# A change to a kernel

A Trainium2 kernel in raw Bass. Each change is traced through the code before it is run; then its result is given, and at the end why.

## The inputs

From the reference program:

~~~python
kernel_name = 'mk_perceiver_d1_seqx_r8_0be8db'
~~~

The reference program's inputs, by name, type and shape:

~~~text
x: float32 [1, 64, 512]
ctx_4096: float32 [1, 6272, 512]
L0_xattn_Wq: float32 [512, 4096]
L0_xattn_bq: float32 [4096]
L0_xattn_Wkv: float32 [512, 2048]
L0_xattn_bkv: float32 [2048]
L0_xattn_Wo: float32 [4096, 512]
L0_xattn_bo: float32 [512]
L0_attn_codes_attn: int32 [4, 512, 512]
L0_attn_scales_attn: float32 [4, 512, 8]
L0_attn_codes_gu: int32 [2, 1792, 512]
L0_attn_scales_gu: float32 [2, 1792, 8]
L0_attn_codes_down: int32 [512, 1792]
L0_attn_scales_down: float32 [512, 28]
L0_attn_lora_A_h: float32 [6, 16, 512]
L0_attn_lora_A_down: float32 [16, 1792]
L0_attn_lora_B_attn: float32 [4, 512, 16]
L0_attn_lora_B_gu: float32 [2, 1792, 16]
L0_attn_lora_B_down: float32 [512, 16]
L0_ffn_W_base: float32 [512, 512]
L0_ffn_b_base: float32 [512]
L0_ffn_enc0: float32 [32, 512]
L0_ffn_enc1: float32 [8, 512]
L0_ffn_coefs0: float32 [3, 512, 32]
L0_ffn_coefs1: float32 [3, 512, 8]
L0_ffn_mask0: bool [3, 512, 32]
L0_ffn_mask1: bool [3, 512, 8]
~~~

## The kernel

This version passes the check below. Parts that the changes do not touch are left out, as marked.

~~~python
from contextlib import ExitStack
import numpy as np
import concourse.bass as bass
from concourse import mybir
ALU = mybir.AluOpType
ACT = mybir.ActivationFunctionType
AX_X = mybir.AxisListType.X
F32 = mybir.dt.float32
F32R = mybir.dt.float32r
I32 = mybir.dt.int32
U16 = mybir.dt.uint16
U8 = mybir.dt.uint8
BF16 = mybir.dt.bfloat16
P = 128
HID = 512
KT = HID // P
TOK = 64
KEYS = 6272
D = 128
NKV = 8
G = 4
NH = NKV * G
ROWS = G * TOK
RT = ROWS // P
CT = 7
CHUNK = CT * P
NCH = KEYS // CHUNK
HALF = CHUNK // 2
SCALE = float(1.0 / np.sqrt(D))
FFN = 1792
FT = FFN // P
RANK = 16
R0, R1, NEXP = 32, 8, 3
RR = R0 + R1
QBLK = 64
NF4 = [-1.0, -0.6961928009986877, -0.5250730514526367, -0.39491748809814453, -0.28444138169288635,
       -0.18477343022823334, -0.09105003625154495, 0.0, 0.07958029955625534, 0.16093020141124725,
       0.24611230194568634, 0.33791524171829224, 0.44070982933044434, 0.5626170039176941,
       0.7229568362236023, 1.0]
TW = 512
def lines_above():
    return [(NF4[p + 1] - NF4[p], NF4[p] - (NF4[p + 1] - NF4[p]) * p) for p in (8, 10, 12, 14)]
def lines_below():
    slopes = [NF4[p] - NF4[p + 1] for p in (0, 2, 4)] + [(NF4[5] - NF4[7]) / 2.0]
    return [(a, -NF4[p] - a * p) for a, p in zip(slopes, (0, 2, 4, 6))]
LINES = lines_above() + lines_below()
ATT_TILES = 4 * KT
GU_COLS = 2 * FFN // TW
GU_TILES = KT * GU_COLS
NT = ATT_TILES + GU_TILES + FT
EXTRA = NT - NCH * NKV
PIECE = CHUNK // 4
PIECES = KT * (CHUNK // PIECE)
PT_TILES = 4
PLACES = 5
FIRST_WQ_PIECE = 5
# ... lines 57 to 66 stand in the diff
def split_matmuls(nc, out, hi, lo, rhi, rlo, start=True, stop=True):
    nc.tensor.matmul(out, hi, rhi, start=start, stop=False)
    nc.tensor.matmul(out, hi, rlo, start=False, stop=False)
    return nc.tensor.matmul(out, lo, rhi, start=False, stop=stop)
def wait_apart(eng, sem, value, passed):
    eng.wait_ge(sem, value)
    eng.sem_inc(passed, 1)
def perceiver_block(nc, x, ctx_t, wq, bq, wkv, bk, bv, wo, bo, codes, scales, lora_a, lora_a_down, lora_b,
                    lora_b_down, w_base, b_base, enc, coefs, mask, fourier, ident_in, out):
    with ExitStack() as top:
        def sem(name):
            return top.enter_context(nc.semaphore(name))
        where = {}
        def sb(stack, name, shape, dt):
            handle = stack.enter_context(nc.sbuf_tensor(name, shape, dt))
            where[name] = nc.sbuf_base - 4 * int(np.prod(shape[1:]))
            return handle
        def psum(stack, name, shape):
            return stack.enter_context(nc.psum_tensor(name, shape, F32))
        weights = nc.dram_tensor("expanded_weights", [NT - EXTRA, P, TW], F32).ap()
        ident = sb(top, "ident", [P, P], F32)
        acc = sb(top, "acc", [P, NKV, RT, D], F32)
        denom = sb(top, "denom", [P, NKV, RT], F32)
        mins = sb(top, "mins", [P, NKV, RT, 4], F32)
        bv_sb = sb(top, "bv_sb", [P, NKV], F32)
        phase1 = ExitStack()
        wkv_hi = sb(phase1, "wkv_hi", [P, KT, 2 * NKV * D], F32R)
        wkv_lo = sb(phase1, "wkv_lo", [P, KT, 2 * NKV * D], F32R)
        q_hi = sb(phase1, "q_hi", [P, NKV, ROWS], F32R)
        q_lo = sb(phase1, "q_lo", [P, NKV, ROWS], F32R)
        bk_sb = sb(phase1, "bk_sb", [P, NKV], F32)
        even_hi = sb(phase1, "ctx_even_hi", [P, KT, CHUNK], F32R)
        even_lo = sb(phase1, "ctx_even_lo", [P, KT, CHUNK], F32R)
        whole(nc, ctx_t, x, wq, bq, wkv, bk, bv, codes, scales, weights, wo, bo, lora_a, lora_a_down, lora_b, lora_b_down,
              w_base, b_base, enc, coefs, mask, fourier, ident_in, out, ident, acc, denom, mins, bk_sb, bv_sb, wkv_hi,
              wkv_lo, q_hi, q_lo, even_hi, even_lo, where, sem, sb, psum)
        phase1.close()
def whole(nc, ctx_t, x, wq, bq, wkv, bk, bv, codes, scales, weights, wo, bo, lora_a, lora_a_down, lora_b, lora_b_down,
          w_base, b_base, enc, coefs, mask, fourier, ident_in, out, ident, acc, denom, mins, bk_sb, bv_sb, wkv_hi,
          wkv_lo, q_hi, q_lo, even_hi, even_lo, where, sem, sb, psum):
    with ExitStack() as st:
        ctx_st = sb(st, "ctx_st", [P, PIECE], F32)
        ctx_hi = [even_hi, sb(st, "ctx_odd_hi", [P, KT, CHUNK], F32R)]
        ctx_lo = [even_lo, sb(st, "ctx_odd_lo", [P, KT, CHUNK], F32R)]
        v_hi = sb(st, "v_hi", [P, CT, 2 * D], F32R)
# ... lines 112 to 114 left out
        probs = sb(st, "probs", [P, RT, CHUNK], F32)
        pt_hi = sb(st, "pt_hi", [P, PT_TILES, ROWS], F32R)
        pt_lo = sb(st, "pt_lo", [P, PT_TILES, ROWS], F32R)
        probs_r = sb(st, "probs_r", [P, RT, CHUNK], F32R)
        ident_r = sb(st, "ident_r", [P, P], F32R)
        o_t = sb(st, "o_t", [P, ROWS], F32)
        small = sb(st, "drop_and_offsets", [P, RT + 4], F32)
        drop, offsets = small[:, 0:RT], small[:, RT:RT + 4]
        alpha = sb(st, "alpha", [P, 4, RT], F32)
        rowsum = sb(st, "rowsum", [P, 4, RT], F32)
# ... lines 125 to 137 left out
        alpha_ready, exp_ready, denom_scaled = sem("alpha_ready"), sem("exp_ready"), sem("denom_scaled")
        pt_psum, pt_rounded, pt_split = sem("pt_psum"), sem("pt_rounded"), sem("pt_split")
        o_psum, o_out, ot_psum, ot_added = sem("o_psum"), sem("o_out"), sem("ot_psum"), sem("ot_added")
# ... lines 141 to 145 left out
        probs_moved, ident_r_in = sem("probs_moved"), sem("ident_r_in")
        NB = NCH * NKV
# ... lines 148 to 182 left out
        RING_ODD = 6
# ... lines 184 to 187 left out
        GU_FIRST = ATT_TILES
# ... lines 189 to 197 left out
        def over(name, shape, place, skip=0):
            return nc.alloc_sbuf_tensor_at(name, shape, F32, offset=where[place] + skip)
# ... lines 200 to 206 left out
        x_in_sb = over("x_in_sb", [TOK, HID], "probs")
        xhat = over("xhat0", [TOK, HID], "probs", 4 * HID)
        stats0 = over("stats0", [TOK, 6], "probs", 8 * HID)
        mv0 = over("mv0", [TOK, 4], "probs", 8 * HID + 32)
# ... lines 211 to 218 left out
        def place_in_turn(place, tensors):
            got, skip = [], 0
            for name, shape in tensors:
                got.append(over(name, shape, place, skip))
# ... lines 223 to 238 left out
        bb_sb, lb_d, e_d, w_four, z2t = place_in_turn("probs", (
# ... lines 240 to 254 left out
        q_psum, q_out, q_turned, q_biased = sem("q_psum"), sem("q_out"), sem("q_turned"), sem("q_biased")
# ... lines 256 to 275 left out
        def tile_quarters(n):
# ... lines 277 to 279 left out
            pair, which = divmod(m - RING_ODD, 4)
            slab = ring_hi if which % 2 == 0 else ring_lo
            first = (which // 2 * NKV + 2 * pair) * D
            return slab[:, :, first:first + 2 * D]
        def last_use(m):
            if m < RING_ODD:
                return v_use(NCH - 2, NKV - 2, CT - 1)
            pair, which = divmod(m - RING_ODD, 4)
            if which < 2:
                return k_use(NCH - 1, 2 * pair, 1)
            return v_use(NCH - 1, 2 * pair, CT - 1)
# ... lines 291 to 294 left out
        def tile_number(n, j):
            tile = 2 * n - NH - (KT if n > FOUR[-1] else 0)
            pair, k = divmod((tile - GU_FIRST) // 2, KT)
            if tile >= GU_FIRST and pair < GU_PAIRS:
                return GU_FIRST + 2 * KT * pair + KT * j + k
# ... lines 300 to 309 left out
        def wkv_piece(slab, w):
            if w == 0 or w == SECOND_KEY:
                return slab[:, :, (w // NKV) * D:(w // NKV + 1) * D]
            first = (w % 2 * NKV + w // 2 * 2) * D
            return slab[:, :, first:first + 2 * D]
        def wkv_turn(w):
            return 2 if w == SECOND_KEY else w if w < 2 else w + 1
        FIRST_PARTS = ((0, 0, 1), (0, 1, 1), (1, 0, 2), (2, 0, 1), (2, 1, 1), (3, 0, 1), (3, 1, 1))
        FIRST_DONE = ((1, 2), (3, 3), (4, 5), (6, 7))
        def place_of(k):
            return 2 * (k % 2) + k // 2
        TURNS = ("z", "a", "y", "z2")
        def step(name):
            if name not in names:
                names[name] = sem(name)
            return names[name]
        block = st.enter_context(nc.Block())
        @block.sync
        def _(sp):
            def load_ctx(s, piece, first=False):
                if not first:
                    sp.wait_ge(ctx_split, PIECES * (s - 1) + piece)
                k, q = piece // 4, piece % 4
                sp.dma_start(ctx_st[:], ctx_t[s, k, :, q * PIECE:(q + 1) * PIECE]).then_inc(ctx_in, 16)
            def codes_of(n, first=False):
                if not first:
                    sp.wait_ge(code_narrow, n)
                sp.dma_start(code[:], codes[n]).then_inc(code_in, 16)
            def scales_of(n, first=False):
                if not first:
                    sp.wait_ge(scaled, n)
                for b in range(2):
                    sp.dma_start(scale[b * QBLK:(b + 1) * QBLK, :],
                                 scales[n, b].partition_broadcast(QBLK)).then_inc(scale_in, 16)
            def load_slot(n):
                if n >= WB:
                    old = n - WB
                    if old in SUMMED:
                        sp.wait_ge(step("qkv_summed"), max(1, old - SUMMED[0] - KT + 1))
                    else:
                        sp.wait_ge(w_used, old + 1 if old < SUMMED[0] else old + 1 - len(SUMMED))
                if WO_SLOTS <= n < SLOTS and n not in FOUR:
                    sp.wait_ge(weight_out, 16 * (tile_number(n, 1) + 1))
                for j in range(2):
                    sp.dma_start(tile_of(n, j), as_quarters(tile_source(n, j))).then_inc(w_in[n % WB], 16)
# ... lines 355 to 366 stand in the diff
                for n in range(first, end):
                    load_slot(n)
            def load_wq(h):
                if h >= 2:
                    sp.wait_ge(q_psum, h - 1)
                sp.dma_start(wq_sb[h % 2][:], wq[:, :, h * TW:(h + 1) * TW]).then_inc(wq_in[h % 2], 16)
            def load_wkv(w):
                sp.dma_start(wkv_piece(wkv_raw, w), wkv_piece(wkv, w)).then_inc(wkv_in[w], 16)
            sp.dma_start(x_in_sb[:], x).then_inc(x_in, 16)
            sp.dma_start(ctx_raw[:, 0], ctx_t[0, 0]).then_inc(first_in[0], 16)
            sp.dma_start(ident[:], ident_in).then_inc(ident_in_sb, 16)
            sp.dma_start(ctx_raw[:, 2], ctx_t[0, 2]).then_inc(first_in[2], 16)
            load_wq(0)
            load_wkv(1)
            load_wq(1)
            codes_of(0, True)
            scales_of(0, True)
            load_wq(2)
            for w in range(2, 4):
                load_wkv(w)
            codes_of(1)
            def chunk(s, last):
                for pair in range(NKV // 2):
                    n = NKV * s + 2 * pair
                    start = n == 0
                    def load(place):
                        piece = ctx_piece(s, pair, place)
                        if piece is not None:
                            load_ctx(s + 1, piece, start and piece == 0)
                    end = last and pair == NKV // 2 - 1
                    if start:
                        load_wq(3)
                        load(0)
                        codes_of(n + 2)
                        load_wq(4)
                        load(1)
# ... lines 403 to 415 stand in the diff
                        load_wkv(7)
                        tile_out(n + 1)
# ... lines 418 to 424 stand in the diff
                    tile_out(n)
                    scales_of(n + 1)
                    load(3)
                    if last:
                        ring_slots(2 * pair)
                    if last and pair == 0:
# ... lines 431 to 437 stand in the diff
                        ring_slots(2 * pair + 1)
                        for dst, src in rows:
                            sp.dma_start(dst, src).then_inc(rows_in, 16)
                        sp.wait_ge(step("lb_o_cleared"), 1)
                        for dst, src in smalls:
                            sp.dma_start(dst, src).then_inc(small_in, 16)
                        sp.wait_ge(scores_psum, 4 * NB)
                        for dst, src in gateds:
                            sp.dma_start(dst, src).then_inc(gated_in, 16)
                        for slot in range(WB, WB + 6):
                            load_slot(slot)
                        codes_of(n + 3)
                    tile_out(n + 1)
                    scales_of(n + 2)
                    if last and not end:
                        ring_slots(2 * pair + 1)
            chunk(0, False)
            for s in range(1, NCH - 1):
                chunk(s, False)
            chunk(NCH - 1, True)
            sp.wait_ge(pt_psum, 4 * NB)
            for slot in range(WB + 6, SLOTS):
                load_slot(slot)
            sp.wait_ge(step("lb_d_cleared"), 1)
            for dst, src in late:
                sp.dma_start(dst, src).then_inc(late_in, 16)
            for slot in range(SLOTS, ITEMS):
                load_slot(slot)
            sp.wait_ge(step("final"), 1)
            sp.dma_start(out[:, HALF_COLS[0]], res[LOWER, :]).then_inc(step("stored"), 16)
            sp.wait_ge(step("stored"), 32)
        @block.gpsimd
        def _(pool):
            def split_ctx(s, piece, half):
                n, k = PIECES * (s - 1) + piece, piece // 4
                keys = slice(piece % 4 * PIECE, (piece % 4 + 1) * PIECE)
                wait_apart(pool, ctx_rounded, n + 1, pool_passed)
                nc.gpsimd.tensor_tensor(ctx_lo[half][:, k, keys], ctx_st[:], ctx_hi[half][:, k, keys].bitcast(F32),
                                        ALU.subtract).then_inc(ctx_split, 1)
            def narrow(n, first=False):
                wait_apart(pool, code_in, 16 * (n + 1), pool_passed)
                if not first:
                    wait_apart(pool, act_lines, 4 * n, pool_passed)
                    wait_apart(pool, pool_lines, 4 * n, pool_passed)
                nc.gpsimd.tensor_copy(code16[:], code[:]).then_inc(code_narrow, 1)
# ... lines 483 to 497 left out
            def join(n):
# ... lines 499 to 507 left out
                place = slots[:, 3, :] if n < NB else extra[:, n - NB, :]
                nc.gpsimd.tensor_tensor(place, slots[:, 0, :], scale[:], ALU.mult).then_inc(scaled, 1)
# ... lines 510 to 518 left out
            def add_rowsum(i, h):
# ... lines 520 to 523 left out
                wait_apart(pool, exp_ready, 2 * i + 2, pool_passed)
# ... lines 525 to 537 left out
            def chunk(s, par, last):
                for pair in range(NKV // 2):
                    n = NKV * s + 2 * pair
                    def split(place):
                        piece = ctx_piece(s, pair, place)
                        if piece is not None:
                            split_ctx(s + 1, piece, 1 - par)
                    if s == 0 and pair == 2:
                        wait_apart(pool, q_split, NKV, pool_passed)
                        nc.gpsimd.memset(acc[:, NKV // 2:NKV], 0.0).then_inc(cleared, 1)
                    if last and pair == 1:
                        sum_coefs()
                    end = last and pair == NKV // 2 - 1
# ... lines 551 to 553 left out
                    add_rowsum(n, 2 * pair)
# ... lines 555 to 561 left out
                    add_rowsum(n + 1, 2 * pair + 1)
# ... lines 563 to 579 left out
            wait_apart(pool, pt_psum, 4 * NB, pool_passed)
# ... lines 581 to 592 left out
        def _(pe):
            def project_keys(place, half, h, c, k):
                cols = slice(h * D, (h + 1) * D)
                keys = slice(c * HALF, (c + 1) * HALF)
                m = split_matmuls(nc, place, wkv_hi[:, k, cols], wkv_lo[:, k, cols],
# ... lines 598 to 601 left out
            def turn_output(i):
                pe.wait_ge(o_out, i + 1)
                if i == 0:
                    pe.wait_ge(q_biased, NKV)
                else:
                    pe.wait_ge(ot_added, i)
                for r in range(RT):
                    m = nc.tensor.transpose(p_ot[:, r * D:(r + 1) * D], o_t[:, r * P:(r + 1) * P], ident[:])
                m.then_inc(ot_psum, 1)
            def turn_probs(i, c):
                if i < NB - 1:
                    pe.wait_ge(probs_moved, 32 * (i + 1))
                else:
                    pe.wait_ge(exp_ready, 2 * i + 2)
                if 4 * i + c >= 2:
                    pe.wait_ge(pt_split, 4 * i + c - 1)
                for t in range(2 * c, min(2 * c + 2, CT)):
                    for r in range(RT):
                        col = (t % 2) * ROWS + r * P
                        keys = slice(t * P, (t + 1) * P)
                        if i < NB - 1:
                            m = nc.tensor.transpose(p_t[:, c % 2, col:col + P].bitcast(F32R), probs_r[:, r, keys], ident_r[:])
                        else:
                            m = nc.tensor.transpose(p_t[:, c % 2, col:col + P], probs[:, r, keys], ident[:])
                m.then_inc(pt_psum, 1)
            def query_product(h):
                pe.wait_ge(wq_in[h % 2], 16 * (h // 2 + 1))
                if h >= LATE_QUERY:
                    pe.wait_ge(q_biased, h)
                elif h >= 1:
                    pe.wait_ge(q_out, h)
                for k in range(KT):
                    for i in range(2):
                        m = nc.tensor.matmul(query_place(h)[HALVES[i], :], xt[:, k], wq_sb[h % 2][:, k, HALF_COLS[i]],
                                             start=(k == 0), stop=(k == KT - 1))
                m.then_inc(q_psum, 1)
            def query_turn(h):
                pe.wait_ge(q_out, h + 1)
                if h >= 1:
                    pe.wait_ge(q_biased, h)
                for k in range(2):
                    m = nc.tensor.transpose(p_ot[:, ROWS + k * P:ROWS + (k + 1) * P], q_part[:, k * D:(k + 1) * D], ident[:])
                m.then_inc(q_turned, 1)
            def scores(i, h):
                if i < NKV:
                    pe.wait_ge(q_split, h + 1)
                for c in range(2):
                    use = kv_number["k", i - 1, c]
                    pe.wait_ge(kv_split, (LAST_KV if i == NB - 1 and c == 1 else use) + 1)
                    for r in range(RT):
# ... lines 652 to 655 left out
            def value_tile(i, h, half, t):
# ... lines 657 to 659 left out
                pair = h // 2 * 2
                cols = slice((NKV + pair) * D, (NKV + pair + 2) * D)
# ... lines 662 to 716 left out
            def turn_attention(h):
# ... lines 718 to 720 left out
                for r in range(RT):
                    m = nc.tensor.transpose(pb[h % 2][:, r * P:(r + 1) * P], acc[:, h, r, :], ident[:])
                m.then_inc(attn_turned, 1)
            def add_low_rank(bank, lhs, rhs):
                for i in range(2):
                    m = nc.tensor.matmul(bank[HALVES[i], 0:TW // 2], lhs, rhs[:, HALF_COLS[i]], start=False, stop=True)
                return m
            def project_out(h, half=None):
                pe.wait_ge(attn_t, h + 1)
                for g in range(0, G, 2) if half is None else (2 * half,):
                    stream(wo_psum, [ot[:, h, (g + j) * TOK:(g + j + 1) * TOK] for j in range(2)], h + g == 0,
                           h == NKV - 1 and g == G - 2)
            def next_keys(i, h, half, c):
                nh, nhalf = (h + 1, half) if h + 1 < NKV else (0, 1 - half)
                if c == 0:
                    pe.wait_ge(scores_out, 4 * i + 1)
                else:
                    pe.wait_ge(scores_out, 4 * i + 4)
                    pe.wait_ge(kv_split, kv_number["k", i, 1] - 1)
                for k in range(KT):
                    project_keys(k_place(h, c), nhalf, nh, c, k)
            def first_block(h, half):
                scores(0, h)
                query_product(1)
                pe.wait_ge(wkv_split, wkv_turn(1) + 1)
                for t in value_tiles(0):
                    if t == 0:
                        query_turn(1)
                    if t == 2:
                        query_product(2)
                    if t == 4:
                        query_turn(2)
                    if t == 5:
                        query_product(3)
                    value_tile(0, h, half, t)
                query_turn(3)
                query_product(4)
                pe.wait_ge(wkv_split, wkv_turn(SECOND_KEY) + 1)
                next_keys(0, h, half, 0)
                query_turn(4)
                query_product(5)
                next_keys(0, h, half, 1)
            def block_work(s, h, half):
                i = NKV * s + h
                scores(i, h)
                if i == 1:
# ... lines 767 to 773 stand in the diff
                    pe.wait_ge(wkv_split, wkv_turn((h + 1) // 2 * 2) + 1)
                if h + 1 == NKV:
# ... lines 776 to 782 stand in the diff
                if i > 2:
                    turn_output(i - 2)
                if s == 0 and h % 2 == 0:
                    pe.wait_ge(wkv_split, wkv_turn(h + 1) + 1)
# ... lines 787 to 799 stand in the diff
                i = NB - 1
                scores(i, NKV - 1)
                turn_probs(i - 1, 0)
                turn_probs(i - 1, 1)
                turn_output(i - 2)
                pe.wait_ge(scores_out, 4 * NB)
                turn_attention(0)
                turn_attention(1)
                project_out(0)
                weigh_values(i - 1, 0, SPLIT_TILE)
                turn_probs(i - 1, 2)
                turn_probs(i - 1, 3)
                project_out(1)
                weigh_values(i - 1, SPLIT_TILE, CT)
                turn_attention(2)
                turn_probs(i, 0)
                turn_attention(3)
                project_out(2)
                turn_output(i - 1)
                turn_probs(i, 1)
                turn_attention(4)
                project_out(3)
                weigh_values(i, 0, SPLIT_TILE)
                turn_probs(i, 2)
                turn_probs(i, 3)
                project_out(4)
            pe.wait_ge(cleared, 1)
            for _ in range(8):
                nc.tensor.matmul(p_t[:, 0, 0:2 * P], acc[:, 0, 0, :], acc[:, 0, :, :].rearrange("p r d -> p (r d)"),
                                 start=True, stop=True)
            pe.wait_ge(wkv_split, 1)
            for k in range(KT):
                for c in range(2):
                    pe.wait_ge(first_split, FIRST_DONE[k][c])
                    project_keys(k_place(NKV - 1, c), 0, 0, c, k)
                if k == 0:
                    pe.wait_ge(ident_in_sb, 16)
                    pe.wait_ge(xhat_ready, 1)
                    for kx in range(KT):
                        t = nc.tensor.transpose(p_ot[:, kx * TOK:(kx + 1) * TOK], xhat[:, kx * P:(kx + 1) * P],
                                                ident[0:TOK, 0:TOK])
                    t.then_inc(xt_psum, 1)
            pe.wait_ge(xt_ready, 1)
            query_product(0)
            query_turn(0)
# ... lines 845 to 861 left out
            turn_output(NB - 1)
# ... lines 863 to 963 left out
                if n == 3:
                    turn_gated(GU_PAIRS)
            low_down(0, FT - EXTRA)
            pe.wait_ge(step("h_t"), GU_STEPS)
            low_down(FT - EXTRA, FT).then_inc(step("low_d"), 1)
            pe.wait_ge(scaled, NT)
            for e in range(EXTRA):
                for i in range(2):
                    nc.tensor.matmul(down_psum[HALVES[i], 0:TW // 2], ht[:, FT - EXTRA + e],
                                     extra[:, e, HALF_COLS[i]], start=False, stop=False)
            pe.wait_ge(late_in, 16 * len(late))
            pe.wait_ge(step("e_d"), 1)
            add_low_rank(down_psum, e_d[:], lb_d[:]).then_inc(step("d_psum"), 1)
            mean_and_turn(1, xb)
            z2ts = [z2t[:, place_of(k)] for k in range(KT)]
            pe.wait_ge(step("copied"), TURNS.index("z2") + 1)
            for k in range(KT):
                for i in range(2):
                    m = nc.tensor.matmul(pb[RANK_BANK][i * TOK:i * TOK + RR, 0:TOK], en[:, k], z2ts[k], start=(k == 0),
                                         stop=(k == KT - 1))
            m.then_inc(step("low_f"), 1)
            swap_moments(1)
            for n in range(KT // 2):
                stream(wo_psum, z2ts[2 * n:2 * n + 2], n == 0)
            pe.wait_ge(step("e_f"), 1)
            pe.wait_ge(step("folded_out"), 1)
            for i in range(2):
                rank_rows = slice(i * TOK, i * TOK + RR)
                m = nc.tensor.matmul(wo_psum[HALVES[i], 0:TW // 2], e_f[rank_rows, :], w_four[rank_rows, :], start=False,
                                     stop=True)
            m.then_inc(step("f_psum"), 1)
        @block.scalar
        def _(act):
            def round_kv(use, dst, src, bias=None):
                act.wait_ge(kv_psum, use + 1)
                nc.scalar.activation(dst, src, ACT.Identity, bias=0.0 if bias is None else bias).then_inc(kv_rounded, 1)
            def round_keys(i, h, c):
                nh = (h + 1) % NKV
                round_kv(kv_number["k", i, c], k_hi[:, c * HALF:(c + 1) * HALF], k_place(h, c), bk_sb[:, nh:nh + 1])
            def round_values(i, t):
                round_kv(kv_number["v", i // 2, t], v_hi[:, t], p_kv[:, v_bank(i, t), 0:2 * D])
            def round_probs(i, c):
                act.wait_ge(pt_psum, 4 * i + c + 1)
                n, at = min(2, CT - 2 * c), 2 * c % PT_TILES
                nc.scalar.activation(pt_hi[:, at:at + n, :].rearrange("p t q -> p (t q)"),
# ... lines 1009 to 1014 stand in the diff
                if piece is None:
                    return
                if s == 0 and piece == FIRST_WQ_PIECE:
                    act.wait_ge(q_split, NKV)
                act.wait_ge(ctx_in, 16 * (PIECES * s + piece + 1))
                keys = slice(piece % 4 * PIECE, (piece % 4 + 1) * PIECE)
                nc.scalar.activation(ctx_hi[1 - par][:, piece // 4, keys], ctx_st[:], ACT.Copy).then_inc(ctx_rounded, 1)
            def lines(n, first=0, last=4):
                act.wait_ge(code_narrow, n + 1)
                for k, (j, slot) in enumerate(ACT_LINES[first:last], first):
                    if n >= 1:
                        if k < 3:
                            act.wait_ge(merged, 6 * (n - 1) + 3 + k)
                        else:
                            act.wait_ge(joined, n)
                    nc.scalar.activation(slots[:, slot, :], code16[:], ACT.Identity, bias=offsets[:, k:k + 1],
                                         scale=LINES[j][0]).then_inc(act_lines, 1)
            def load_table(function, place):
                nc.scalar.activation(spare[:, place:place + 1], ident[:, 0:1], function)
            def root(n):
                act.wait_ge(step("variance"), n + 1)
                nc.scalar.activation(mv[:, n, 3:4], mv[:, n, 2:3], ACT.Sqrt).then_inc(step("deviation"), 1)
            def divide(h):
                act.wait_ge(inverted, h + 1)
                act.wait_ge(ot_added, (NCH - 1) * NKV + h + 1)
                for r in range(RT):
                    m = nc.scalar.activation(acc[:, h, r, :], acc[:, h, r, :], ACT.Copy, scale=denom[:, h, r:r + 1])
                m.then_inc(divided, 1)
            def query_out(h):
                act.wait_ge(q_psum, h + 1)
                if h >= 1:
                    act.wait_ge(q_turned, h)
                nc.scalar.activation(q_part[:], query_place(h), ACT.Copy).then_inc(q_out, 1)
            def round_first(k, c, n):
                act.wait_ge(first_in[k], 16)
                keys = slice(c * HALF, (c + n) * HALF)
                nc.scalar.activation(even_hi[:, k, keys], ctx_raw[:, k, keys], ACT.Copy).then_inc(first_rounded, 1)
            def round_wkv(w):
                act.wait_ge(wkv_in[w], 16)
                nc.scalar.activation(wkv_piece(wkv_hi, w), wkv_piece(wkv_raw, w), ACT.Copy).then_inc(wkv_rounded, 1)
            def weigh(i, h, half, r):
                now = 0 if half else 3
                if r == 0:
                    act.wait_ge(max_ready, i + 1)
# ... lines 1059 to 1064 stand in the diff
                round_values(0, 0)
                weigh(0, 0, 0, 1)
                for t in range(1, CT):
# ... lines 1068 to 1073 stand in the diff
                        round_wkv(SECOND_KEY)
                    if t == 4:
                        round_wkv(2)
                query_out(4)
                round_keys(0, 0, 0)
                query_out(5)
                round_ctx(0, 0, 0, 1)
                round_keys(0, 0, 1)
                lines(1)
            def block_work(s, h, half, last):
                i = NKV * s + h
                if i >= 2:
# ... lines 1086 to 1100 stand in the diff
                    round_ctx(s, h, half, 3)
                for n, t in enumerate(value_tiles(i)[:SPLIT_TILE]):
                    round_values(i, t)
                    if n == 1 and i < NKV - 2:
                        round_wkv(h + 2)
                    elif n == 1:
                        lines(i + 1, 0, 1)
                    if n == 2:
                        lines(i + 1, 0 if i < NKV - 2 else 1, 2)
                    if h % 2 == 0 and n == 2:
                        round_ctx(s, h, half, 1)
                if i == 1:
                    lines(i + 1, 0, 2)
                round_keys(i, h, 1)
                if i == 1:
                    query_out(6)
                for t in value_tiles(i)[SPLIT_TILE:]:
                    round_values(i, t)
                round_ctx(s, h, half, 2 if h % 2 == 0 else 4)
                if last and h >= 2:
                    divide(h - 2)
                lines(i + 1, 2, 4)
            def last_block():
                i = NB - 1
                output_out(i - 2)
                round_probs(i - 1, 0)
                round_probs(i - 1, 1)
                weigh(i, NKV - 1, 0, 0)
                weigh(i, NKV - 1, 0, 1)
                round_probs(i - 1, 2)
                round_probs(i - 1, 3)
                divide(NKV - 3)
                output_out(i - 1)
                for c in range(2):
                    round_probs(i, c)
                divide(NKV - 2)
                for c in range(2, 4):
                    round_probs(i, c)
            act.dma_start(wkv_piece(wkv_raw, 0), wkv_piece(wkv, 0)).then_inc(wkv_in[0], 16)
            for k in (1, 3):
                act.dma_start(ctx_raw[:, k], ctx_t[0, k]).then_inc(first_in[k], 16)
            act.dma_start(wkv_piece(wkv_raw, SECOND_KEY), wkv_piece(wkv, SECOND_KEY)).then_inc(wkv_in[SECOND_KEY], 16)
            round_wkv(0)
            act.wait_ge(var_ready, 1)
            nc.scalar.activation(mv0[:, 3:4], mv0[:, 2:3], ACT.Sqrt).then_inc(std_ready, 1)
# ... lines 1146 to 1153 left out
            query_out(0)
# ... lines 1155 to 1182 left out
        def _(dve):
# ... lines 1184 to 1202 left out
            def add_output(i, h):
                dve.wait_ge(alpha_ready, i + 1)
                dve.wait_ge(ot_psum, i + 1)
                par = h % 4
                for r in range(RT):
# ... lines 1208 to 1210 left out
            def score_stats(i, h, half):
                now = 0 if half else 3
                if i > 0:
                    dve.wait_ge(probs_moved, 32 * i)
                for c in range(2):
                    for r in range(RT):
                        dve.wait_ge(scores_psum, 4 * i + 2 * c + r + 1)
                        nc.vector.tensor_scalar(probs[:, r, c * HALF:(c + 1) * HALF], s_place(h, c, r), -SCALE, None,
# ... lines 1219 to 1231 left out
            def merge(n, k):
# ... lines 1233 to 1236 left out
                elif k == 1:
                    dve.wait_ge(pool_lines, 4 * n + 2)
                    larger(2, 3)
                elif k == 2:
                    dve.wait_ge(merged, 6 * n + 2)
                    larger(0, 2)
                elif k == 3:
                    dve.wait_ge(act_lines, 4 * n + 4)
                    larger_or_zero(4, 5)
                elif k == 4:
# ... lines 1247 to 1301 left out
            def finish_query(h):
                dve.wait_ge(q_turned, h + 1)
                if h >= 1:
                    dve.wait_ge(q_split, h)
                for i in range(2):
                    m = nc.vector.tensor_tensor(q_f[:, i * P:(i + 1) * P].rearrange("p (k t) -> p k t", k=2),
                                                p_ot[:, ROWS:2 * ROWS].rearrange("p (k i t) -> p k i t", k=2, i=2)[:, :, i],
                                                bq_sb[:, G * h + 2 * i:G * h + 2 * i + 2].unsqueeze(2).broadcast_to(
                                                    [P, 2, TOK]), ALU.add)
                m.then_inc(q_biased, 1)
                dve.wait_ge(q_biased, h + 1)
                nc.vector.tensor_copy(q_hi[:, h], q_f[:]).then_inc(q_rounded, 1)
                dve.wait_ge(q_rounded, h + 1)
                nc.vector.tensor_tensor(q_lo[:, h], q_f[:], q_hi[:, h].bitcast(F32), ALU.subtract).then_inc(q_split, 1)
            def split_first(part, k, c, n):
                dve.wait_ge(first_rounded, part + 1)
                keys = slice(c * HALF, (c + n) * HALF)
                nc.vector.tensor_tensor(even_lo[:, k, keys], ctx_raw[:, k, keys], even_hi[:, k, keys].bitcast(F32),
                                        ALU.subtract).then_inc(first_split, 1)
            def split_wkv(w):
                dve.wait_ge(wkv_rounded, wkv_turn(w) + 1)
                nc.vector.tensor_tensor(wkv_piece(wkv_lo, w), wkv_piece(wkv_raw, w), wkv_piece(wkv_hi, w).bitcast(F32),
                                        ALU.subtract).then_inc(wkv_split, 1)
            def first_block():
                score_stats(0, 0, 0)
                for t in range(CT):
                    split_values(0, t)
                    if t < 6:
                        merge(0, t)
                    if t in (1, 3, 6):
                        finish_query({1: 1, 3: 2, 6: 3}[t])
                    if t == 3:
                        split_wkv(SECOND_KEY)
                    if t == 4:
                        split_wkv(2)
                split_keys(0, 0, 0)
                finish_query(4)
                split_keys(0, 0, 1)
            def block_work(s, h, half, last):
                i = NKV * s + h
                score_stats(i, h, half)
                split_probs(i - 1, 0)
                split_probs(i - 1, 1)
                merge(i, 0)
                if i == 1:
                    finish_query(5)
                merge(i, 1)
# ... lines 1349 to 1355 stand in the diff
                    split_wkv(3)
                if i == 6:
                    dve.wait_ge(cleared, 2)
                if i > 2:
                    add_output(i - 2, (h - 2) % NKV)
                if last and h >= 2:
                    invert(h - 2)
                tiles = value_tiles(i)[:SPLIT_TILE]
                for n in range(3):
                    if n < len(tiles):
                        split_values(i, tiles[n])
                    merge(i, 3 + n)
                if 1 < i < NKV - 2:
                    split_wkv(h + 2)
# ... lines 1370 to 1378 stand in the diff
            def last_block():
                i = NB - 1
                score_stats(i, NKV - 1, 0)
                split_probs(i - 1, 0)
                split_probs(i - 1, 1)
                attention_t(0)
                attention_t(1)
                add_output(i - 2, NKV - 3)
                invert(NKV - 3)
                merge(i, 0)
                merge(i, 1)
                split_probs(i - 1, 2)
                split_probs(i - 1, 3)
                merge(i, 2)
                merge(i, 3)
                attention_t(2)
                split_probs(i, 0)
                attention_t(3)
                add_output(i - 1, NKV - 2)
                invert(NKV - 2)
                split_probs(i, 1)
                attention_t(4)
                merge(i, 4)
                split_probs(i, 2)
                split_probs(i, 3)
                merge(i, 5)
            dve.wait_ge(x_in, 16)
            nc.vector.bn_stats(stats0[:], x_in_sb[:]).then_inc(ln_step, 1)
            dve.wait_ge(ln_step, 1)
            nc.vector.bn_aggr(mv0[:, 0:2], stats0[:]).then_inc(ln_step, 1)
            dve.wait_ge(ln_step, 2)
            nc.vector.tensor_scalar(mv0[:, 2:3], mv0[:, 1:2], EPS, None, ALU.add).then_inc(var_ready, 1)
            split_wkv(0)
            dve.wait_ge(std_ready, 1)
            nc.vector.reciprocal(mv0[:, 2:3], mv0[:, 3:4]).then_inc(ln_step, 1)
            dve.wait_ge(ln_step, 3)
            nc.vector.tensor_scalar(xhat[:], x_in_sb[:], mv0[:, 0:1], mv0[:, 2:3], ALU.subtract,
                                    ALU.mult).then_inc(xhat_ready, 1)
            for part, (k, c, n) in enumerate(FIRST_PARTS):
                split_first(part, k, c, n)
                if part == 2:
                    dve.wait_ge(xt_psum, 1)
                    nc.vector.tensor_copy(xt[:], p_ot[:, 0:KT * TOK].rearrange("p (k t) -> p k t", k=KT)).then_inc(
                        xt_ready, 1)
            dve.wait_ge(vecs_in, 48)
            for c in range(2):
                split_keys(-1, NKV - 1, c)
            finish_query(0)
# ... lines 1427 to 1594 left out
~~~

## The check

Each version is built for the chip and then run in the instruction-level simulator with its race detector on. The run must end, and the outputs must be finite and agree with the reference within bounds. A version can fail by a data race, a semaphore race, a deadlock, NaN or inf, wrong values, a read of memory that it has not written, or a refusal by the build. The simulator fills memory that was never written with NaN and refuses most reads of bytes that still belong to an earlier tile.

## Change 1, to the kernel above

~~~diff
--- before.py
+++ after.py
@@ -57,10 +57,10 @@
 def ctx_piece(s, pair, place):
     if s > 0:
         piece = PLACES * pair + place
-    elif pair == 0:
-        piece = (0, 1, PIECES, 2, 3)[place]
+    elif pair < 2:
+        piece = ((0, 1, PIECES, 2, 3), (4, PIECES, 5, 6, 7))[pair][place]
     else:
-        piece = PLACES * pair + place - 1
+        piece = PLACES * pair + place - 2
     return piece if piece < PIECES and s < NCH - 1 else None
 EPS = 1e-5
 HIGHEST = 3.0e38
@@ -355,12 +355,6 @@
             def tile_out(n):
                 sp.wait_ge(scaled, n + 1)
                 sp.dma_start(weights[n], slots[:, 3, :]).then_inc(weight_out, 16)
-            def move_probs(i):
-                if i > 0:
-                    sp.wait_ge(pt_psum, 4 * i)
-                for r in range(RT):
-                    sp.wait_ge(exp_ready, 2 * i + 1 + r)
-                    sp.dma_start(probs_r[:, r].bitcast(F32), probs[:, r]).then_inc(probs_moved, 16)
             def ring_slots(h):
                 first, end = AHEAD[h]
                 sp.wait_ge(kv_psum, max(last_use(m) for m in range(first, end)) + 1)
@@ -403,13 +397,11 @@
                         load_wq(5)
                         load_wkv(4)
                         load_wkv(5)
-                        move_probs(n)
                         tile_out(n)
                         scales_of(n + 1)
                         load_wq(6)
                         load_wq(7)
                         load(3)
-                        move_probs(n + 1)
                         codes_of(n + 3)
                         load(4)
                         load_wkv(6)
@@ -418,7 +410,6 @@
                         scales_of(n + 2)
                         continue
                     load(0)
-                    move_probs(n)
                     codes_of(n + 2)
                     load(1)
                     load(2)
@@ -431,7 +422,6 @@
                         for dst, src in ((co, coefs), (mk, mask)):
                             sp.dma_start(dst[:], src).then_inc(coef_in, 16)
                     if not end:
-                        move_probs(n + 1)
                         codes_of(n + 3)
                     load(4)
                     if end:
@@ -767,7 +757,7 @@
                     query_turn(5)
                     pe.wait_ge(ident_r_in, 16)
                 if i == 2:
-                    query_product(7)
+                    query_turn(6)
                 turn_probs(i - 1, 0)
                 turn_probs(i - 1, 1)
                 if s == 0 and h + 1 < NKV:
@@ -776,7 +766,7 @@
                     pe.wait_ge(ctx_split, PIECES * (s + 1))
                 next_keys(i, h, half, 0)
                 if i == 2:
-                    query_turn(7)
+                    query_product(7)
                 weigh_values(i - 1, 0, SPLIT_TILE)
                 turn_probs(i - 1, 2)
                 turn_probs(i - 1, 3)
@@ -787,13 +777,13 @@
                 for t in value_tiles(i)[:SPLIT_TILE]:
                     value_tile(i, h, half, t)
                 if i == 2:
-                    turn_output(0)
+                    query_turn(7)
                 next_keys(i, h, half, 1)
                 if i == 1:
                     query_product(6)
                 weigh_values(i - 1, SPLIT_TILE, CT)
-                if i == 1:
-                    query_turn(6)
+                if i == 2:
+                    turn_output(0)
                 for t in value_tiles(i)[SPLIT_TILE:]:
                     value_tile(i, h, half, t)
             def last_block():
@@ -1009,6 +999,8 @@
                                      p_t[:, c % 2, 0:n * ROWS], ACT.Copy).then_inc(pt_rounded, 1)
             def output_out(i):
                 act.wait_ge(o_psum, i + 1)
+                if i == 1:
+                    act.wait_ge(ot_psum, i)
                 nc.scalar.activation(o_t[:], p_o[:, 0:ROWS], ACT.Copy).then_inc(o_out, 1)
             def round_ctx(s, h, par, place):
                 piece = ctx_piece(s, h // 2, place)
@@ -1059,6 +1051,12 @@
                     nc.scalar.activation(alpha[:, h % 4, :], drop, ACT.Exp).then_inc(alpha_ready, 1)
                 nc.scalar.activation(probs[:, r, :], probs[:, r, :], ACT.Exp, bias=mins[:, h, r, now:now + 1],
                                      scale=-1.0, accum_out=rowsum[:, h % 4, r:r + 1]).then_inc(exp_ready, 1)
+            def move_probs(i):
+                if i > 0:
+                    act.wait_ge(pt_psum, 4 * i)
+                act.wait_ge(exp_ready, 2 * i + 2)
+                for r in range(RT):
+                    act.dma_start(probs_r[:, r].bitcast(F32), probs[:, r]).then_inc(probs_moved, 16)
             def first_block():
                 query_out(1)
                 weigh(0, 0, 0, 0)
@@ -1068,6 +1066,8 @@
                     if t in (2, 5):
                         query_out(2 if t == 2 else 3)
                     round_values(0, t)
+                    if t == 1:
+                        move_probs(0)
                     if t == 2:
                         round_ctx(0, 0, 0, 0)
                     if t == 3:
@@ -1086,15 +1086,16 @@
                     output_out(i - 2)
                 round_probs(i - 1, 0)
                 round_probs(i - 1, 1)
-                if i == 2:
-                    query_out(7)
                 weigh(i, h, half, 0)
                 weigh(i, h, half, 1)
                 round_keys(i, h, 0)
                 if h % 2 == 0:
                     round_ctx(s, h, half, 0)
+                if i == 2:
+                    query_out(7)
                 round_probs(i - 1, 2)
                 round_probs(i - 1, 3)
+                move_probs(i)
                 if i == 1:
                     round_wkv(3)
                 if h % 2 == 1:
@@ -1349,7 +1350,7 @@
                 split_keys(i, h, 0)
                 merge(i, 2)
                 if i == 2:
-                    finish_query(7)
+                    finish_query(6)
                 split_probs(i - 1, 2)
                 split_probs(i - 1, 3)
                 if i == 1:
@@ -1370,9 +1371,8 @@
                 for t in tiles[3:]:
                     split_values(i, t)
                 split_keys(i, h, 1)
-                if i == 1:
-                    finish_query(6)
                 if i == 2:
+                    finish_query(7)
                     add_output(0, 0)
                 for t in value_tiles(i)[SPLIT_TILE:]:
                     split_values(i, t)
~~~

### Trace

1. Hunks in order.
- `ctx_piece`: pieces 4 onward for s = 0 shift by one place. This touches `ctx_st`, the odd `ctx_hi`/`ctx_lo`, and `ctx_in`, `ctx_rounded`, `ctx_split`.
- SP: `move_probs` and its three calls go (`probs`, `probs_r`, `probs_moved`).
- PE block 2: `query_turn(6)` first, `query_product(7)` after `next_keys(..,0)`, `query_turn(7)` before `next_keys(..,1)`, `turn_output(0)` after the second `weigh_values`. Block 1 loses `query_turn(6)`.
- ACT: `output_out(1)` gains a wait on `ot_psum`. `move_probs` arrives, called in the first block at t = 1 and in each `block_work`. `query_out(7)` moves later.
- DVE: `finish_query(6)` moves later, into block 2, and `finish_query(7)` moves later within block 2.

2. Piece coverage. KT = 4 and CHUNK/PIECE = 4, so PIECES = 16. For s = 0, pair 0 gives 0, 1, none, 2, 3; pair 1 gives 4, none, 5, 6, 7; pair 2 gives 8..12; pair 3 gives 13, 14, 15 and then 16, 17, which become None. Every piece appears once, in order. SP, ACT and pool all call this one function, so the counts `16 * (PIECES * s + piece + 1)` and `n + 1` still match.

3. Does each DMA of `move_probs(i)` have its orders?
- Read of `probs`: `act.wait_ge(exp_ready, 2 * i + 2)` covers both in-place Exp writes.
- Overwrite of `probs_r`: `act.wait_ge(pt_psum, 4 * i)` means the four `turn_probs(i-1, c)` groups have completed.
- Readers: PE waits `probs_moved` at 32(i+1). DVE waits 32i before `score_stats(i)` rewrites `probs`.

For i = 0 the values are 2 and 32; for i = 100, 202, 400 and 3232. The last move is i = NB-2, in the last `block_work`. `last_block` has none, matching the PE branch that reads `probs` directly.

4. Can a partial count satisfy a `probs_moved` wait? The Trainium skill's DMA page warns that two DMAs sharing a semaphore give meaningless intermediate counts. The waits here are only at multiples of 32, where both DMAs of a block are complete. Block i's pair cannot begin before `pt_psum` reaches 4i, and PE passed 32i before that. The count is exact, and ACT already issues DMAs in this kernel.

5. Does the ACT wait stall for ever? In block i it follows `round_probs(i-1, 3)`, which already waited for `pt_psum` 4i. In the first block both `weigh` calls are issued before t = 1. DVE `score_stats(1)` needs 32, and ACT reaches that issue after `round_values(0, 1)`, which needs no block 1 work.

6. Does an early `move_probs(0)` meet an old tenant of `probs_r`? SP used to issue it after `load_wq(5)` with `q_psum` at 4; now its own wait is only `exp_ready` 2. The overlay list is partly left out. Of the printed names over `probs`, the early ones (`x_in_sb`, `xhat0`, `stats0`, `mv0`) are finished by `xt_ready`, before any score. Nothing printed lies in `probs_r`. The hidden placements stay open.

7. Does SP lose an order it used elsewhere? The loads into context, codes and scales keep their own waits. `ring_slots` waits on `kv_psum`, `gateds` on `scores_psum`, the later slots on `pt_psum` 4·NB. `rows` has only the preceding `ring_slots` and tile waits. Its destinations are left out, so whether the removed `exp_ready` wait guarded it cannot be settled.

8. Query chain, PE block 2. `query_turn(6)` needs `q_out` 7 (`query_out(6)`, ACT block 1) and `q_biased` 6 (`finish_query(5)`, DVE block 1). `finish_query(6)` follows `split_keys(2, h, 0)` and `merge(2, 2)`; the keys come from `next_keys(2,..,0)`, which PE issues before `query_product(7)`. That product needs `q_biased` 7 if 7 >= LATE_QUERY, otherwise `q_out` 7, and both are reachable. No circle.

9. `query_out(7)` on ACT now sits after `round_keys(2, h, 0)` and piece 4. It needs `q_psum` 8, hence at most `finish_query(6)`. DVE work before that needs `lines(2)`, done in block 1, and the rounded keys, done earlier on ACT. `query_turn(7)` then has `q_out` 8 and `q_biased` 7. `finish_query(7)` follows `split_keys(2, h, 1)`, whose matmuls follow `query_turn(7)` on PE. This closes.

10. `p_ot` as one bank. `query_turn(7)` waits `q_biased` 7, so DVE has left columns ROWS.. of query 6. `turn_output(0)` waits `q_biased` NKV = 8, so query 7 has been read too. DVE calls `finish_query(7)` before `add_output(0, 0)`; the reverse order would have locked against that wait. `q_part` is rewritten only after `q_turned` 7.

11. `o_t` between outputs. Usually `turn_output(i-2)` precedes the last `weigh_values(i-1)`, so `o_psum` orders the next `output_out`. In block 2 `turn_output(0)` comes after it, so `o_psum` 2 says nothing about the read of `o_t`. The added `act.wait_ge(ot_psum, 1)` supplies that order. PE does not need `output_out(1)` until `turn_output(1)` in block 3. `output_out(0)` ran at the start of ACT block 2, so `o_out` 1 is available. For output 2, `turn_output(1)` again precedes the last `weigh_values(2)`.

12. Piece 5 and the query storage. `if s == 0 and piece == FIRST_WQ_PIECE: act.wait_ge(q_split, NKV)` now runs at place 2, the end of ACT block 2. At place 1, ACT would have waited before `round_keys(2,..,1)`, on which `finish_query(7)` depends. The remap removes that circle.

13. Piece 4 may now be rounded while product 7 still reads `wq_sb`; formerly `query_out(7)` stood in front. The guard constant says the query weights begin at piece 5. The overlay lines are left out, but the named boundary puts piece 4 outside.

14. Pool and the end of chunk 0. Piece 15 is at place 2 of pair 3: ACT rounds it at the end of block 6, SP loads it before `tile_out(6)`. PE in block 7 waits `ctx_split` 16 before `next_keys(7,..,0)`. If pool split place 2 only after work needing `merge(7, 2)`, a circle would form. Pool's order is left out. In later chunks place 3 is rounded in the odd block before its values, and its load needs place 2 split, so place 2 comes before `join` of the odd block. A circle would need a narrower misplacement.

15. Weighing. The riskiest new access is the late `turn_output(0)` reading `o_t` against `output_out(1)`, closed by `act.wait_ge(ot_psum, i)`. The relocated DMA has both its orders, and the reordered queries have a consistent chain. What remains is hidden: the `probs_r` overlays, the destinations of `rows`, and pool's place 2. No printed line leads to a fault, so a pass is the forecast.

Verdict before the run: it passes the check (chance of passing: 77 in 100).

### Result

The version passed the check. It also gave the right result on a Trainium2 chip.

## Why change 1 passed

A near version failed with a data race:

~~~text
RaceCondition: Single-core race (core 0)
WRITE(o_t) without proper synchronization with prior op READ(o_t) which is PE instruction #427, but this WRITE is only synchronized with PE instructions through #426.
Prior Instruction I-3792 :  PE Matmult wait:S[q_biased]>=8 out=[dt.float32@p_ot_set:[[512, 128], [1, 128]]] in=[dt.float32@ident_set:[[128, 128], [1, 128]], dt.float32@o_t_set:[[256, 128], [1, 128]]] start_tensor_calc=True stop_tensor_calc=True is_transpose=True tile_size=(128, 128) tile_position=(0, 0) 
[cut]
~~~

From that version to this one:

~~~diff
--- before.py
+++ after.py
@@ -1000,4 +1000,6 @@
             def output_out(i):
                 act.wait_ge(o_psum, i + 1)
+                if i == 1:
+                    act.wait_ge(ot_psum, i)
                 nc.scalar.activation(o_t[:], p_o[:, 0:ROWS], ACT.Copy).then_inc(o_out, 1)
             def round_ctx(s, h, par, place):
~~~

The weakest place is `o_t` in block 2. `turn_output(0)` now stands after `weigh_values(i - 1, SPLIT_TILE, CT)`, so PE finishes output 1 before its transposes read output 0 from `o_t`. The wait in `output_out(1)`, `act.wait_ge(o_psum, i + 1)`, therefore reaches 2 without covering those reads. The added `act.wait_ge(ot_psum, i)`, with i = 1, does cover them: `turn_output(0)` raises `ot_psum` on its last transpose.

The near version lacks only that wait. Its message names the write of `o_t`, a PE transpose #427 that waits `q_biased` >= 8, and synchronisation only through #426. Only `turn_output(0)` has that wait and reads `o_t`; #426 is likely the matmul that raised `o_psum` to 2, since that increment is in left-out lines.

Before the change, `turn_output(0)` preceded the second `weigh_values(1)`. The Trainium skill's TensorE page says matmuls complete in program order, so `o_psum` 2 then implied the read was over. From block 3 on, `turn_output(i - 2)` still precedes that `weigh_values`, which is why the guard is needed for i = 1 alone. The deciding rule comes from the code and the message: a semaphore orders only what its incrementing instruction follows.

The trace in hindsight. The forecast was right. Step 11 decided it: it found that `o_psum` 2 no longer covers the read of `o_t` and named the guard the near version lacks.

Step 3 is false where it says "for i = 100, 202, 400 and 3232". NB is 7 · 8 = 56, so there is no block 100; the last move is i = 54, with `exp_ready` 110, `pt_psum` 216 and `probs_moved` 1760; the formulas hold.

Step 1 miscounts twice. The diff removes four calls of `move_probs` from SP, not three, and for s = 0 piece 4 keeps its place: only pieces 5 onward shift.

Step 11 goes too far where it says that PE does not need `output_out(1)` until `turn_output(1)`. In block 3 `weigh_values(2, 0, SPLIT_TILE)` comes earlier on PE, and if it writes `p_o`, as its role suggests (its body is left out), it must not overwrite what `output_out(1)` reads. The added wait still closes no circle, because `turn_output(0)` stands in PE block 2, before both.

Steps 6, 7, 13 and 14 rested on left-out lines: the tenants of `probs_r`, the destinations of `rows`, the place of the query weights, and pool's order. The simulator pass settles these for its race and deadlock checks; the chip run shows a right result, not the absence of every race.

To carry over. When a PE read of a single buffer is moved behind the matmuls whose semaphore releases the next writer of that buffer, check that the writer also has a wait that covers the moved read, such as one on a semaphore raised by it, at least for the trip whose order changed.
